# A change to a kernel

A Trainium2 kernel in raw Bass. Each change is traced through the code before it is run; then its result is given, and at the end why.

## The inputs

From the reference program:

~~~python
kernel_name = 'mk_adaln_d1_jaxref_r8_2d99ca'
_drawn_inputs = setup_inputs
def setup_inputs(seed: int=0):
    np.random.seed(seed)
    _w = jnp.asarray
    def _L0_attn_setup():
        import jax, jax.numpy as jnp
        import numpy as np
        B, S, D = (2, 256, 128)
        H = 16
        DK = 128
        DV = 128
        EPS = 1e-05
        key = jax.random.key(seed)
        k1, k2, k3, k4 = jax.random.split(key, 4)
        x = jax.random.normal(k1, (B, S, D), dtype=jnp.float32)
        Wq = jax.random.normal(k2, (DK, D), dtype=jnp.float32) * 0.02
        Wk = jax.random.normal(k3, (DK, D), dtype=jnp.float32) * 0.02
        Wv = jax.random.normal(k4, (DV, D), dtype=jnp.float32) * 0.02
        return {'x': x, 'Wq': Wq, 'Wk': Wk, 'Wv': Wv}
    _L0_attn_in = _L0_attn_setup()
    def _L0_ffn_setup():
        import jax, jax.numpy as jnp
        import numpy as np
        B, S, D, H, E, K = (2, 256, 128, 256, 8, 2)
        key = jax.random.key(seed)
        ks = jax.random.split(key, 8)
        s_in = 1.0 / np.sqrt(D)
        s_hid = 1.0 / np.sqrt(H)
        return {'x': jax.random.normal(ks[0], (B, S, D), dtype=jnp.float32), 'w1': jax.random.normal(ks[1], (E, D, H), dtype=jnp.float32) * s_in, 'b1': jax.random.normal(ks[2], (E, H), dtype=jnp.float32) * 0.01, 'w2': jax.random.normal(ks[3], (E, D, H), dtype=jnp.float32) * s_in, 'b2': jax.random.normal(ks[4], (E, H), dtype=jnp.float32) * 0.01, 'w3': jax.random.normal(ks[5], (E, H, D), dtype=jnp.float32) * s_hid, 'b3': jax.random.normal(ks[6], (E, D), dtype=jnp.float32) * 0.01, 'gate_w': jax.random.normal(ks[7], (D, E), dtype=jnp.float32) * s_in}
    _L0_ffn_in = _L0_ffn_setup()
    _L0_c = _w((lambda *s: np.random.randn(*s).astype(np.float32) * 0.05)(16, 128))
    _L0_wmod = _w((lambda *s: np.random.randn(*s).astype(np.float32) * 0.05)(128, 6 * 128) * 128 ** (-0.5))
    _d = {'L0_attn_x': _L0_attn_in['x'], 'L0_attn_Wq': _L0_attn_in['Wq'], 'L0_attn_Wk': _L0_attn_in['Wk'], 'L0_attn_Wv': _L0_attn_in['Wv'], 'L0_ffn_w1': _L0_ffn_in['w1'], 'L0_ffn_b1': _L0_ffn_in['b1'], 'L0_ffn_w2': _L0_ffn_in['w2'], 'L0_ffn_b2': _L0_ffn_in['b2'], 'L0_ffn_w3': _L0_ffn_in['w3'], 'L0_ffn_b3': _L0_ffn_in['b3'], 'L0_ffn_gate_w': _L0_ffn_in['gate_w'], 'L0_c': _L0_c, 'L0_wmod': _L0_wmod}
    _x0 = _d['L0_attn_x']
    _d['L0_attn_x'] = jax.random.normal(jax.random.fold_in(jax.random.key(seed), 1), (16, 512, 128), dtype=_x0.dtype)
    del _x0
    return _d
def setup_inputs(seed=0):
    import zlib
    import numpy as np
    out = dict(_drawn_inputs(seed))
    spreads = {}
    factors = {'L0_attn_Wq': 8.0,
     'L0_attn_Wk': 8.0,
     'L0_attn_Wv': 8.0,
     'L0_ffn_b1': 50.381,
     'L0_ffn_b2': 53.035,
     'L0_ffn_b3': 30.673}
    for name, (base, spread) in spreads.items():
        noise = np.random.default_rng([zlib.crc32(name.encode()), seed]).standard_normal(out[name].shape)
        drawn = base * np.exp(spread * noise) if base else spread * noise
        out[name] = jnp.asarray(drawn.astype(out[name].dtype))
    for name, factor in factors.items():
        out[name] = (out[name] * factor).astype(out[name].dtype)
    return out
~~~

## The kernel

This version passes the check below. Parts that the changes do not touch are left out, as marked.

~~~python
from contextlib import ExitStack
import numpy as np
import concourse.bass as bass
from concourse import mybir
F32 = mybir.dt.float32
BF16 = mybir.dt.bfloat16
F32R = mybir.dt.float32r
U32 = mybir.dt.uint32
I32 = mybir.dt.int32
ALU = mybir.AluOpType
ACT = mybir.ActivationFunctionType
AX_X = mybir.AxisListType.X
P = 128
NB, S, D = 16, 512, 128
HEADS, DK = 16, 8
G = D // DK
TOK = S // HEADS
PARTS = 3
Q_SLOTS = ((0, 3, 0), (3, 2, 1), (5, 1, 2))
K_SLOTS = (0, 3), (3, 2), (5, 1)
ROWS = 6 * DK
HALF = 64
N8 = HEADS // 2
# ... lines 24 to 26 left out
LOADS = 2 * len(Q_SLOTS)
MOVES = 2
PAIR = 2 * TOK
MCOLS = 32
BUFS = 3
TT = S // P
# ... lines 33 to 35 left out
GROUPS = ((0, 12), (12, 16))
BLK = 512
BT = BLK // P
BLOCKS = [((last - first) * S * 2 + E * (BLK - 1)) // BLK for first, last in GROUPS]
CAPS = [(last - first) * S + BLK for first, last in GROUPS]
# ... lines 41 to 44 left out
IDLE_TOKEN = 2 * NB * S
# ... lines 46 to 51 left out
DMA = 16
FRONT = ("x_turn", "q", "k", "v")
def misc_uses(b):
    uses = [
        (1, "max_rows", b - 1, 1), (5, "h_turn", b - 3, 0), (7, "logits", b - 3, 0), (12, "pos", b - 3, 0), (8, "mean", b - 2, 0),
        (9, "max_rows", b, 0), (10, "var", b - 2, 0), (15, "z_turn", b - 2, 0),
    ]
    uses += [(q, what, b + 2, 0) for q, what in ((3, "x_turn"), (4, "q"), (6, "k"), (11, "v"))]
# ... lines 60 to 66 stand in the diff
    return sorted(u for u in uses if 0 <= u[2] < NB)
def misc_table():
    order = [("x_turn", 0, 0), ("q", 0, 0), ("k", 0, 0), ("v", 0, 0)]
    for b in range(NB + 1):
        order += [u[1:] for u in misc_uses(b)]
    order += [
        ("pos", 13, 0), ("z_turn", 14, 0), ("h_turn", 14, 0), ("logits", 14, 0), ("mean", 15, 0), ("pos", 14, 0),
        ("var", 15, 0), ("z_turn", 15, 0), ("h_turn", 15, 0), ("logits", 15, 0), ("pos", 15, 0), ("count", 1, 0),
# ... lines 75 to 77 left out
def misc_index(what, b, g=0):
    return MISC[(what, b, g)]
# ... lines 80 to 83 left out
def build(nc, x, wqT, wkT, wvT, w1, b1T, w2, b2T, w3, b3, gate_w, cT, wmod, out):
    ctx = ExitStack()
    with ctx:
        def sb(name, shape, dt=F32):
            return ctx.enter_context(nc.sbuf_tensor(name, shape, dt))
        def sem(name):
# ... lines 90 to 97 stand in the diff
        inv_dram = dram("inv_dram", [2, G, S])
        x2_dram = dram("x2_dram", [NB, S, D])
        mod_dram = dram("mod_dram", [NB, 3 * D])
        b3_dram = dram("b3_dram", [E, PARTS, D], BF16)
        rows_dram = dram("rows_dram", [SPARE + IDLE * BLK, WIDE])
        y2_dram = dram("y2_dram", [IDLE_TOKEN + IDLE * BLK, D])
# ... lines 104 to 108 left out
        before = sb("before", [P, P])
        ones = sb("ones", [P, P])
        ones_bf = sb("ones_bf", [PARTS, P], BF16)
# ... lines 112 to 128 left out
        v_land = sb("v_land", [P, HEADS * 4, DK])
        Vt = sb("Vt", [P, 2, HEADS * 4, 2 * DK])
        probs = sb("probs", [P, 8, S])
        x_in = sb("x_in", [P, TT, D])
        x_stats = sb("x_stats", [P, TT, 6])
        x_mv = sb("x_mv", [P, TT, 2])
        x_ve = sb("x_ve", [P, TT])
        x_rstd = sb("x_rstd", [P, TT])
        x_shift = sb("x_shift", [P, TT])
        x_norm = sb("x_norm", [P, TT, D])
        hT = sb("hT", [P, S])
        q_f = sb("q_f", [P, S])
        k_f = sb("k_f", [P, S])
        v_f = sb("v_f", [P, TT, D])
        q_rest = sb("q_rest", [P, S])
        k_rest = sb("k_rest", [P, S])
        q_parts = sb("q_parts", [P, PARTS, S], BF16)
        k_parts = sb("k_parts", [P, PARTS, S], BF16)
        neg_max = sb("neg_max", [P, 2, 2, MCOLS // 2])
        max_rest = sb("max_rest", [P, 2, MCOLS // 2])
        max_parts = sb("max_parts", [P, 2, PARTS, MCOLS // 2], BF16)
        max_rows = sb("max_rows", [PARTS * MCOLS, P], BF16)
        o_sb = sb("o_sb", [P, 2, S])
# ... lines 152 to 154 left out
        h_back = sb("h_back", [P, S])
        x_back = sb("x_back", [P, TT, D])
        den_inv = sb("den_inv", [P, S])
        attn = sb("attn", [P, S])
        y = sb("y", [P, S])
# ... lines 160 to 169 left out
        z = sb("z", [P, S])
        x2_out = sb("x2_out", [P, TT, D])
        mod_all = sb("mod_all", [P, 2, 3, D])
        f_stats = sb("f_stats", [P, TT, 6])
        f_mv = sb("f_mv", [P, TT, 2])
        f_ve = sb("f_ve", [P, TT])
        f_rstd = sb("f_rstd", [P, TT])
        f_shift = sb("f_shift", [P, TT])
        f_norm = sb("f_norm", [P, TT, D])
        f_scaled = sb("f_scaled", [P, TT, D])
        rows = sb("rows", [P, 2, 2, TT, WIDE])
        h2T = sb("h2T", [P, S])
# ... lines 182 to 213 left out
        with ExitStack() as attention:
            for i in range(BUFS):
                Qt.append(attention.enter_context(nc.sbuf_tensor(f"Qt{i}", [P, N8, S], BF16)))
                Kt.append(attention.enter_context(nc.sbuf_tensor(f"Kt{i}", [P, N8, S], BF16)))
# ... lines 218 to 222 left out
        b3_parts = Kt[1][0:E].rearrange("p n q -> p (n q)")[:, 0:PARTS * D].rearrange("e (i c) -> e i c", i=PARTS)
# ... lines 224 to 227 left out
        b3_in = [sb(f"b3_in{i}", [PARTS, D], BF16) for i in range(RING)]
# ... lines 229 to 238 left out
        bank = [ctx.enter_context(nc.psum_tensor(f"bank{i}", [P, S], F32)) for i in range(8)]
# ... lines 240 to 266 left out
        s_misc_full = sem("s_misc_full")
# ... lines 268 to 272 left out
        s_x_rstd = sem("s_x_rstd")
        s_x_shift = sem("s_x_shift")
        s_x_norm = sem("s_x_norm")
        s_h_stored = sem("s_h_stored")
        s_split_q = [sem(f"s_split_q{i}") for i in range(4)]
        s_split_k = [sem(f"s_split_k{i}") for i in range(4)]
        s_q_stored = sem("s_q_stored")
        s_k_stored = sem("s_k_stored")
        s_v_stored = sem("s_v_stored")
        s_q_landed = sem("s_q_landed")
        s_k_landed = sem("s_k_landed")
        s_v_relaid = sem("s_v_relaid")
        s_v_loaded = sem("s_v_loaded")
        s_a = sem("s_a")
        s_max = sem("s_max")
        s_split_max = [sem(f"s_split_max{i}") for i in range(4)]
        s_max_moved = sem("s_max_moved")
# ... lines 290 to 308 left out
        s_y_shift = sem("s_y_shift")
# ... lines 310 to 317 left out
        s_f_rstd = sem("s_f_rstd")
        s_f_shift = sem("s_f_shift")
        s_f_norm = sem("s_f_norm")
        s_f_scaled = sem("s_f_scaled")
# ... lines 322 to 365 left out
        def has(b, first, last):
            return not isinstance(b, int) or first <= b <= last
# ... lines 368 to 379 left out
        def split(eng, src, rest, parts, done, k):
            eng.tensor_copy(parts[:, 0], src).then_inc(done[0], 1)
            eng.wait_ge(done[0], k + 1)
            eng.tensor_tensor(rest, src, parts[:, 0], ALU.subtract).then_inc(done[1], 1)
# ... lines 384 to 386 left out
            eng.tensor_tensor(parts[:, 2], rest, parts[:, 1], ALU.subtract).then_inc(done[3], 1)
# ... lines 388 to 392 left out
        def _(sp):
# ... lines 394 to 398 left out
            def x_load(b):
                if later(b):
                    wait_apart(sp, s_x_norm, TT * b)
                sp.dma_start(x_in[:], x[b].rearrange("(t p) c -> p t c", p=P)).then_inc(s_x_in, DMA)
            def front_store(b, what):
                if what == "x_turn":
                    wait_apart(sp, s_misc_read, misc_index("x_turn", b) + 1)
# ... lines 406 to 420 stand in the diff
                    sp.wait_ge(s_v_loaded, b * 4 * DMA)
                    sp.dma_start(v_dram.rearrange("(t p) c -> p t c", p=P), v_f[:]).then_inc(s_v_stored, DMA)
            def q_load(b):
                buf = b % BUFS
                if b >= BUFS:
                    sp.wait_ge(s_b, (b - BUFS + 1) * STEPS)
                elif b:
                    sp.wait_ge(s_w_rest, 2)
                sp.wait_ge(s_q_stored, (b + 1) * PARTS * DMA)
                for a in range(2):
# ... lines 431 to 437 stand in the diff
                buf = b % BUFS
                if b >= BUFS:
                    sp.wait_ge(s_b, (b - BUFS + 1) * STEPS)
                elif b == 0:
                    sp.wait_ge(s_clear, 3)
                else:
                    sp.wait_ge(s_clear_odd, 2 * b)
                    sp.wait_ge(s_b3_stored, DMA)
                sp.wait_ge(s_k_stored, (b + 1) * PARTS * DMA)
                for a in range(2):
# ... lines 448 to 454 stand in the diff
                    wait_apart(sp, s_v_relaid, b)
                sp.wait_ge(s_v_stored, (b + 1) * DMA)
                for g in range(4):
                    sp.dma_start(
                        v_land[32 * g:32 * g + TOK].rearrange("p (n i) d -> p n (i d)", n=HEADS),
                        v_dram.rearrange("(n p) (g w) -> g p n w", p=TOK, g=4)[g]).then_inc(s_v_loaded, DMA)
            def back_load(b, par):
# ... lines 462 to 467 left out
                for a in range(2):
                    for i in range(2):
                        row = 32 * (a + 2 * i)
                        sp.dma_start(den[HALF * a:HALF * a + HALF, TOK * i:TOK * i + TOK],
                                     o_dram[par, row + DK].rearrange("j (g s) -> j g s", s=TOK))\
                            .then_inc(s_den, DMA)
                for a in range(2):
                    for i in range(2):
                        row = 32 * (a + 2 * i)
                        sp.dma_start(num[:, 2 * a + i],
                                     o_dram[par, row:row + DK].rearrange("d j (g s) -> g d j s", s=TOK))\
# ... lines 479 to 482 left out
            def inv_load(b, par):
                sp.wait_ge(s_inv_stored, (b + 1) * DMA)
                sp.dma_start(den_inv[:], inv_dram[par].rearrange("(g o) s -> g o s", o=1).broadcast_to([G, DK, S]))\
                   .then_inc(s_back, DMA)
            def x_back_load(b):
                if later(b):
                    wait_apart(sp, s_misc_read, misc_index("z_turn", b - 1) + 1)
                sp.dma_start(x_back[:], x[b].rearrange("(t p) c -> p t c", p=P)).then_inc(s_x_back, DMA)
            def x2_store(b):
                wait_apart(sp, s_misc_read, misc_index("z_turn", b) + 1)
                sp.dma_start(x2_dram[b].rearrange("(t p) c -> p t c", p=P), x2_out[:]).then_inc(s_x2_stored, DMA)
            def mod_load(f):
# ... lines 495 to 498 left out
                sp.dma_start(mod_all[:, f % 2].rearrange("p j c -> p (j c)"), mod_dram[f:f + 1]
                             .broadcast_to([P, 3 * D])).then_inc(s_mod_all[f % 2], DMA)
# ... lines 501 to 511 left out
            def group_ready(g):
                for par in range(2):
                    count = sum(1 for f in range(GROUPS[g][1]) if f % 2 == par)
                    sp.wait_ge(s_scattered[par], 2 * TT * count * DMA)
# ... lines 516 to 529 left out
            def result_load(b):
# ... lines 531 to 535 left out
                sp.dma_start(gb_in[:, b % 2], mod_dram[b:b + 1, 2 * D:3 * D].broadcast_to([P, D]))\
# ... lines 537 to 540 left out
                sp.dma_start(y2_in[:, b % 2].rearrange("p t k c -> p t (k c)"),
                             y2_dram[2 * S * b:2 * S * (b + 1)].rearrange("(t p k) c -> p t (k c)", p=P, k=2))\
                    .then_inc(s_y2_in[b % 2], DMA)
# ... lines 544 to 582 stand in the diff
                    idle_fill(2 * b - 1)
            x_load(0)
            for dst, src in ((w_raw[0], w1), (w_raw[1], w2)):
# ... lines 586 to 592 left out
            front_store(0, "x_turn")
            x_load(1)
            front_store(0, "q")
            front_store(0, "k")
            q_load(0)
            k_load(0)
            front_store(0, "v")
            v_load(0)
# ... lines 601 to 633 left out
        def _(pool):
# ... lines 635 to 665 left out
            def split_q(b):
                wait_apart(pool, s_misc_read, misc_index("q", b) + 1)
                if later(b):
                    wait_apart(pool, s_q_stored, b * PARTS * DMA)
                split(pool, q_f[:], q_rest[:], q_parts, s_split_q, b)
            def split_k(b):
                wait_apart(pool, s_misc_read, misc_index("k", b) + 1)
                if later(b):
                    wait_apart(pool, s_k_stored, b * PARTS * DMA)
                split(pool, k_f[:], k_rest[:], k_parts, s_split_k, b)
            def split_max(b, side):
                n = 2 * b + side
                pool.wait_ge(s_max, (n + 1) * STEPS // 2)
                if n:
                    pool.wait_ge(s_misc_full, misc_index("max_rows", (n - 1) // 2, (n - 1) % 2) + 1)
                split(pool, neg_max[:, side], max_rest[:], max_parts[:].rearrange("p a i n -> p i a n"), s_split_max, n)
            def relay_v(b, par):
                wait_apart(pool, s_v_loaded, (b + 1) * 4 * DMA)
                if later(b, 2):
                    wait_apart(pool, s_pv, (b - 1) * QUADS)
                pool.tensor_copy(Vt[:, par, :, 0:DK], v_land[:]).then_inc(s_v_relaid, 1)
# ... lines 687 to 698 stand in the diff
            def y_normal(b):
                pool.wait_ge(s_y_rstd, b + 1)
                if b:
                    pool.wait_ge(s_z, b)
                pool.tensor_tensor(y_scale[:], mod[:, 2, b:b + 1], y_rstd[:], ALU.mult).then_inc(s_y_scale, 1)
                pool.wait_ge(s_y_scale, b + 1)
                if b:
                    pool.wait_ge(s_misc_full, misc_index("z_turn", b - 1) + 1)
                pool.tensor_scalar(z[:], y[:], y_mean[:], y_scale[:], ALU.subtract, ALU.mult).then_inc(s_z, 1)
            def add_h(b):
                pool.wait_ge(s_back, (b + 1) * 6 * DMA)
                for a in range(2):
                    half = slice(S // 2 * a, S // 2 * (a + 1))
                    pool.tensor_tensor(attn[:, half].rearrange("p (j i s) -> p j i s", j=4, i=2),
                                       num[:, 2 * a:2 * a + 2].rearrange("p i (j s) -> p j i s", s=TOK),
                                       den_inv[:, half].rearrange("p (j i s) -> p j i s", j=4, i=2), ALU.mult)\
# ... lines 715 to 718 left out
                pool.tensor_tensor(y[:], attn[:], h_back[:], ALU.add).then_inc(s_y, 1)
            def front_power(f):
                pool.wait_ge(s_f_ve, f + 1)
# ... lines 722 to 734 stand in the diff
                                   ALU.mult).then_inc(s_f_scaled, 1)
                pool.wait_ge(s_f_scaled, f + 1)
                if f >= 2:
# ... lines 738 to 740 left out
                for k in range(2):
                    pool.tensor_tensor(rows[:, par, k, :, 0:D], f_scaled[:],
                                       mod_all[:, par, 0].unsqueeze(1).broadcast_to([P, TT, D]), ALU.add)\
                        .then_inc(s_h_row, 1)
                tokens(f)
            def tokens(f):
                if f >= NB - 2:
                    pool.wait_ge(s_scattered[f % 2], 2 * TT * (f // 2) * DMA)
                for k in range(2):
                    pool.iota(rows[:, f % 2, k, :, AT_TOKEN].bitcast(I32), [[2 * P, TT]], base=2 * S * f + k,
# ... lines 751 to 757 left out
            def front_hits(f):
# ... lines 759 to 761 left out
                if f:
                    pool.wait_ge(s_misc_full, misc_index("pos", f - 1) + 1)
# ... lines 764 to 789 left out
                                            rows[:, f % 2, k, t], None).then_inc(s_scattered[f % 2], DMA)
            def stage(b, par):
                if has(b, 1, NB):
# ... lines 793 to 798 stand in the diff
                    front_rows(b - 3)
                if b in (1, 2):
                    idle_rows(2 * b - 2)
                if b == 0:
# ... lines 803 to 809 stand in the diff
                    add_h(b - 2)
                if has(b, 1, NB - 3):
# ... lines 812 to 814 left out
                if has(b, 0, NB - 1):
# ... lines 816 to 818 left out
                    split_k(2)
                if has(b, 3, NB):
# ... lines 821 to 829 stand in the diff
                    scatter(b - 3, 0)
            x_power(0)
            pool.wait_ge(s_x_rstd, 1)
# ... lines 833 to 849 left out
            def piece(n):
                steps = {
                    0: lambda: (front_slots(NB - 3), scatter(NB - 3, 0)), 1: lambda: (front_power(NB - 2), scatter(NB - 3, 1)),
                    2: lambda: add_h(NB - 1), 3: lambda: tokens(NB - 2), 5: lambda: front_hits(NB - 2),
                    7: lambda: (front_slots(NB - 2), scatter(NB - 2, 0)), 8: lambda: scatter(NB - 2, 1),
                    9: lambda: y_power(NB - 1), 11: lambda: front_power(NB - 1), 12: lambda: tokens(NB - 1),
# ... lines 856 to 864 left out
        def _(dve):
# ... lines 866 to 870 left out
            def modulation():
# ... lines 872 to 876 left out
                link(dve.tensor_scalar(mod_sign[:], gates, 0.0, 2.0, ALU.is_ge, ALU.mult))
                link(dve.tensor_scalar(mod_sign[:], mod_sign[:], 1.0, None, ALU.subtract))
                link(dve.tensor_tensor(mod_abs[:], mod_sign[:], gates, ALU.mult))
                link(dve.tensor_scalar(mod_abs[:], mod_abs[:], 0.25, None, ALU.max))
                dve.tensor_tensor(gates, mod_sign[:], mod_abs[:], ALU.mult).then_inc(s_mod, 1)
# ... lines 882 to 889 left out
            def front_stats(b, tiles):
                if tiles[0] == 0:
                    dve.wait_ge(s_x_in, (b + 1) * DMA)
                    if b >= 2:
                        dve.wait_ge(s_x_norm, TT * b)
                for t in tiles:
                    dve.bn_stats(x_stats[:, t], x_in[:, t]).then_inc(s_x_stats, 1)
            def front_shift(b):
                dve.wait_ge(s_x_rstd, b + 1)
                if b:
                    dve.wait_ge(s_x_norm, TT * b)
                dve.scalar_tensor_tensor(x_shift[:], x_mv[:, :, 0], -1.0, x_rstd[:], ALU.mult, ALU.mult)\
                    .then_inc(s_x_shift, 1)
# ... lines 903 to 924 left out
            def end_dev(b):
                dve.wait_ge(s_misc_full, misc_index("mean", b) + 1)
# ... lines 927 to 929 left out
                dve.wait_ge(s_misc_read, misc_index("mean", b) + 1)
                dve.tensor_tensor(y_dev[:], y_mv[:, 0:1], y_mean[:], ALU.subtract).then_inc(s_y_dev, 1)
                dve.wait_ge(s_y_dev, b + 1)
                dve.tensor_tensor(y_dev2[:], y_dev[:], y_dev[:], ALU.mult).then_inc(s_y_dev2, 1)
                dve.wait_ge(s_y_dev2, b + 1)
                dve.tensor_tensor(y_sq[:], y_dev2[:], y_mv[:, 1:2], ALU.add).then_inc(s_y_sq, 1)
            def end_var(b):
                dve.wait_ge(s_misc_full, misc_index("var", b) + 1)
                dve.tensor_scalar(y_ve[:], misc[:, 0:1], EPS, None, ALU.add).then_inc(s_misc_read, 1)
            def end_shift(b):
                dve.wait_ge(s_y_rstd, b + 1)
                if later(b):
                    dve.wait_ge(s_z, b)
                dve.tensor_tensor(y_scale[:], mod[:, 2, bass.ds(b, 1)], y_rstd[:], ALU.mult).then_inc(s_y_scale, 1)
                dve.wait_ge(s_y_scale, b + 1)
                dve.scalar_tensor_tensor(y_shift[:], y_mean[:], -1.0, y_scale[:], ALU.mult, ALU.mult)\
                    .then_inc(s_y_shift, 1)
            def end_x2(b):
                dve.wait_ge(s_misc_full, misc_index("z_turn", b) + 1)
                if later(b):
                    dve.wait_ge(s_x2_stored, b * DMA)
                    dve.wait_ge(s_f_norm, TT * b)
# ... lines 952 to 954 left out
            def front_x2(f):
                dve.wait_ge(s_misc_read, misc_index("z_turn", f) + 1)
                for t in range(TT):
                    dve.bn_stats(f_stats[:, t], x2_out[:, t]).then_inc(s_f_stats, 1)
                if f:
                    dve.wait_ge(s_f_norm, TT * f)
                aggregate(f_stats, f_mv, f_ve, f, s_f_stats, s_f_mv, s_f_ve)
            def front_rows(f):
                par = f % 2
                dve.wait_ge(s_f_norm, TT * (f + 1))
                dve.wait_ge(s_mod_all[par], (f // 2 + 1) * DMA)
                dve.tensor_tensor(f_scaled[:], f_norm[:], mod_all[:, par, 1].unsqueeze(1).broadcast_to([P, TT, D]),
                                  ALU.mult).then_inc(s_f_scaled, 1)
                dve.wait_ge(s_f_scaled, f + 1)
                dve.wait_ge(s_scattered[par], 2 * TT * (f // 2) * DMA)
                dve.tensor_tensor(rows[:, par, 0, :, 0:D], f_scaled[:],
                                  mod_all[:, par, 0].unsqueeze(1).broadcast_to([P, TT, D]), ALU.add).then_inc(s_h_row, 1)
            def front_shift2(f):
                dve.wait_ge(s_f_rstd, f + 1)
                dve.scalar_tensor_tensor(f_shift[:], f_mv[:, :, 0], -1.0, f_rstd[:], ALU.mult, ALU.mult).then_inc(s_f_shift, 1)
            def front_top(f):
                dve.wait_ge(s_misc_full, misc_index("logits", f) + 1)
                dve.tensor_copy(logits[:].rearrange("p t e -> p (t e)"), misc[:, 0:TT * E]).then_inc(s_misc_read, 1)
                dve.wait_ge(s_misc_read, misc_index("logits", f) + 1)
# ... lines 979 to 983 left out
                dve.tensor_tensor(top_gap[:], top[:, :, 0], top[:, :, 1], ALU.subtract).then_inc(s_gap, 1)
            def front_pick(f):
                dve.wait_ge(s_top, TT * (f + 1))
                dve.tensor_tensor(tied[:], logits[:].unsqueeze(1).broadcast_to([P, 2, TT, E]),
                                  top[:, :, 0:2].rearrange("p t k -> p k t").unsqueeze(3).broadcast_to([P, 2, TT, E]),
                                  ALU.is_equal).then_inc(s_tied, 1)
                codes = code8[:].unsqueeze(1).broadcast_to([P, TT, E])
                dve.wait_ge(s_tied, f + 1)
                dve.tensor_tensor(coded[:], tied[:], code8[:].unsqueeze(1).unsqueeze(1).broadcast_to([P, 2, TT, E]),
                                  ALU.mult).then_inc(s_coded, 1)
                if f:
                    dve.wait_ge(s_hits, f)
                for k in range(2):
# ... lines 997 to 999 left out
                    dve.tensor_tensor(pick[:, k], best[:, k].unsqueeze(2).broadcast_to([P, TT, E]), codes,
                                      ALU.is_equal).then_inc(s_pick, 1)
                    if k == 0:
                        dve.wait_ge(s_pick, 2 * f + 1)
                        dve.scalar_tensor_tensor(coded[:, 1], pick[:, 0], -2.0 * E, coded[:, 1], ALU.mult, ALU.add)                            .then_inc(s_coded, 1)
            def front_score(f):
# ... lines 1006 to 1012 left out
                dve.tensor_tensor(score[:, 1], gap_exp[:], score[:, 0], ALU.mult).then_inc(s_score, 1)
            def front_place(f):
                dve.wait_ge(s_misc_full, misc_index("pos", f) + 1)
                dve.tensor_tensor(placed[:], pick[:], misc[:, 0:TT * E].rearrange("p (t e) -> p t e", e=E)
                                  .unsqueeze(1).broadcast_to([P, 2, TT, E]), ALU.mult).then_inc(s_misc_read, 1)
                dve.wait_ge(s_misc_read, misc_index("pos", f) + 1)
# ... lines 1019 to 1021 left out
            def table(g):
# ... lines 1023 to 1028 left out
                dve.wait_ge(s_misc_full, misc_index("count", g) + 1)
# ... lines 1030 to 1032 left out
                dve.tensor_tensor(n_f[:], misc[0:1, 0:E], region[0:1, g], ALU.subtract).then_inc(s_misc_read, 1)
                dve.wait_ge(s_misc_read, misc_index("count", g) + 1)
# ... lines 1035 to 1037 left out
                put(dve.tensor_tensor(upto_all[:], first_e[:], blocks_f[:].unsqueeze(1).broadcast_to([1, E, E]), ALU.mult))
                put(dve.tensor_reduce(upto[:], upto_all[:], AX_X, ALU.add))
                put(dve.scalar_tensor_tensor(jump[:], blocks_f[:], -float(BLK), jump_base[:, g], ALU.mult, ALU.add))
                put(dve.tensor_tensor(passed[:, 0:nb], block_no[:, 0:nb].unsqueeze(2).broadcast_to([1, nb, E]),
                                      upto[:].unsqueeze(1).broadcast_to([1, nb, E]), ALU.is_ge))
# ... lines 1043 to 1045 left out
                put(dve.tensor_tensor(jumped[:, 0:nb], passed[:, 0:nb], jump[:].unsqueeze(1).broadcast_to([1, nb, E]),
                                      ALU.mult))
                put(dve.tensor_reduce(block_at_f[:, 0:nb], jumped[:, 0:nb], AX_X, ALU.add))
                put(dve.scalar_tensor_tensor(block_at_f[:, 0:nb], block_no[:, 0:nb], float(BLK), block_at_f[:, 0:nb],
                                             ALU.mult, ALU.add))
                put(dve.tensor_scalar(block_at[g][:, 0:nb], block_at_f[:, 0:nb], float(BASES[g]), None, ALU.add))
                assert step[0] == TABLE * (g + 1)
            def stage(b, par):
                for r in range(QUADS):
                    if b == NB and r == 4:
                        table(0)
                    top, pick, score = (12, 12, 15) if b == NB else (8, 9, 11)
                    stats, dev, var = (10, 13, 15) if b == NB else (7, 9, 11)
# ... lines 1059 to 1064 stand in the diff
                            front_pick(b - 3)
                        if r == score:
                            front_score(b - 3)
                        if r == 13 and b < NB:
                            front_place(b - 3)
# ... lines 1070 to 1080 stand in the diff
                        if r == stats:
                            end_stats(b - 2)
                        if r == dev:
# ... lines 1084 to 1089 stand in the diff
                        end_x2(b - 2)
            def first_front():
                modulation()
                front_stats(0, range(TT))
                aggregate(x_stats, x_mv, x_ve, 0, s_x_stats, s_x_mv, s_x_ve)
                front_shift(0)
# ... lines 1096 to 1098 left out
            dve.wait_ge(s_misc_read, misc_index("q", 0) + 1)
            split(dve, q_f[:], q_rest[:], q_parts, s_split_q, 0)
            dve.wait_ge(s_misc_read, misc_index("k", 0) + 1)
            split(dve, k_f[:], k_rest[:], k_parts, s_split_k, 0)
            front_stats(1, range(TT))
            aggregate(x_stats, x_mv, x_ve, 1, s_x_stats, s_x_mv, s_x_ve)
            for k in range(2):
                dve.wait_ge(s_w_first, k + 1)
                at = slice(HID * k, HID * (k + 1))
                dve.tensor_tensor(w12_parts[:, :, 1, at], w_raw[k], w12_parts[:, :, 0, at].bitcast(F32), ALU.subtract)\
                    .then_inc(s_w_rest, 1)
            front_shift(1)
            over_stages(dve, stage)
            def piece(n):
                steps = {
                    0: lambda: (front_place(NB - 3), end_inv(NB - 1)), 1: lambda: (end_x2(NB - 2), front_x2(NB - 2)),
                    2: lambda: front_shift2(NB - 2), 3: lambda: (front_rows(NB - 2), end_stats(NB - 1)),
                    5: lambda: (front_top(NB - 2), front_pick(NB - 2)), 6: lambda: (front_score(NB - 2), end_dev(NB - 1)),
                    7: lambda: front_place(NB - 2), 8: lambda: end_var(NB - 1), 10: lambda: end_shift(NB - 1),
                    11: lambda: (end_x2(NB - 1), front_x2(NB - 1)), 12: lambda: front_shift2(NB - 1),
# ... lines 1119 to 1126 left out
            def rest(n):
# ... lines 1128 to 1130 left out
                dve.tensor_tensor(ht_rest[n % 2][:], ht_bank[:], ht_first[n % 2][:].bitcast(F32), ALU.subtract)\
                    .then_inc(s_ht_rest, 1)
            def gate(n, c):
# ... lines 1134 to 1137 left out
                dve.scalar_tensor_tensor(hidden[n % 2][:, c], up_value[c][:], w3b_cur[n % 3][:, HC * D + HC + c:HC * D + HC + c + 1],
                                         gate_act[c], ALU.add, ALU.mult).then_inc(s_hid, 1)
            def weigh(n):
# ... lines 1141 to 1143 left out
                dve.tensor_tensor(y_rows[n % Y_RING][:], y_bank[:].rearrange("p (t c) -> p t c", t=BT),
                                  row_in[n % RING][:, :, AT_W:AT_W + 1].broadcast_to([P, BT, D]), ALU.mult)\
                    .then_inc(s_y_row, 1)
            def finish(b):
# ... lines 1148 to 1154 left out
                dve.tensor_tensor(y_gated, y_sum, gb_in[:, b % 2].unsqueeze(1).broadcast_to([P, TT, D]), ALU.mult)\
# ... lines 1156 to 1175 left out
        def _(act):
# ... lines 1177 to 1179 left out
            def evacuate(what, b, g=0):
                act.wait_ge(s_misc_full, misc_index(what, b, g) + 1)
                if what == "x_turn":
                    if later(b):
                        act.wait_ge(s_h_stored, b * DMA)
                    ins = act.activation(hT[:], misc[:], ACT.Identity, bias=mod[:, 0, bass.ds(b, 1)],
                                         scale=mod[:, 1, bass.ds(b, 1)])
# ... lines 1187 to 1198 left out
                if what == "max_rows":
                    if g or later(b):
                        act.wait_ge(s_max_moved, (2 * b + g) * MOVES * DMA)
                    ins = act.activation(max_rows[:], misc_bf[0:PARTS * MCOLS, 0:P], ACT.Copy)
                if what == "h_turn":
                    if later(b):
                        act.wait_ge(s_misc_full, misc_index("logits", b - 1) + 1)
                    ins = act.activation(h2T[:], misc[:], ACT.Copy)
                ins.then_inc(s_misc_read, 1)
            def front_norm(b, tiles):
                if tiles[0] == 0:
                    act.wait_ge(s_x_shift, b + 1)
                    if later(b):
                        act.wait_ge(s_misc_full, misc_index("x_turn", b - 1) + 1)
                for t in tiles:
# ... lines 1214 to 1220 stand in the diff
            def max_move(b, side):
                act.wait_ge(s_misc_read, misc_index("max_rows", b, side) + 1)
                for a in range(2):
                    row, at = HALF * a + ROWS, PARTS * MCOLS // 2 * a
                    act.dma_start(Qt[b % BUFS][row:row + PARTS, 4 * side:4 * side + 4]
                                  .rearrange("i n (c p) -> i (n c) p", p=P),
                                  max_rows[at:at + PARTS * MCOLS // 2]).then_inc(s_max_moved, DMA)
# ... lines 1228 to 1243 left out
                act.dma_start(o_dram[b % 2, :, g], o_sb[:, g % 2]).then_inc(s_o_stored[g % 2], DMA)
            def front_gap(f):
                act.wait_ge(s_gap, f + 1)
# ... lines 1247 to 1257 stand in the diff
                    for q, what, ub, g in misc_uses(b):
                        if q == r - 1 and what == "max_rows":
                            max_move(ub, g)
                    done = r - 1 + QUADS - LAG
                    if 1 <= r <= LAG + 1 and done % 4 == 0 and has(b, 1, NB):
                        o_store(b - 1, done // 4 - 1)
                for r in range(QUADS):
                    before(r)
                    if r < LAG and has(b, 1, NB):
                        exps(b - 1, r + QUADS - LAG, lambda: halfway(r))
                    elif r >= LAG and has(b, 0, NB - 1):
# ... lines 1269 to 1271 left out
                    if r <= LAG and (r + QUADS - LAG) % 4 == 0 and has(b, 1, NB):
                        copy_o(b - 1, (r + QUADS - LAG) // 4 - 1)
            front_norm(0, range(TT))
            for what in ("x_turn", "q", "k", "v"):
# ... lines 1276 to 1279 left out
            front_norm(1, range(TT))
            over_stages(act, stage)
            def piece(n):
                steps = {
                    3: lambda: front_norm2(NB - 2), 4: lambda: row_copy(NB - 2),
                    5: lambda: evacuate("h_turn", NB - 2), 6: lambda: front_gap(NB - 2), 11: lambda: end_z(NB - 1),
                    13: lambda: front_norm2(NB - 1), 14: lambda: row_copy(NB - 1),
                    15: lambda: evacuate("h_turn", NB - 1), 16: lambda: front_gap(NB - 1),
# ... lines 1288 to 1298 stand in the diff
            def first(n):
                act.wait_ge(s_ht, n + 1)
                if n >= 2:
# ... lines 1302 to 1317 left out
            def silu(n, c):
# ... lines 1319 to 1323 left out
                act.activation(gate_act[c], up_gate[c][:], ACT.Silu, bias=w3b_cur[n % 3][:, HC * D + c:HC * D + c + 1])\
# ... lines 1325 to 1343 left out
        def _(pe):
# ... lines 1345 to 1355 left out
            def fill(what, b, g=0):
                n = misc_index(what, b, g)
                if n:
                    pe.wait_ge(s_misc_read, n)
                if what == "x_turn":
                    pe.wait_ge(s_x_norm, TT * (b + 1))
                    for t in range(TT):
                        ins = pe.transpose(misc[:, P * t:P * t + P], x_norm[:, t], ident[:])
# ... lines 1364 to 1370 left out
                if what == "max_rows":
                    pe.wait_ge(s_split_max[3], 2 * b + g + 1)
                    ins = pe.transpose(misc_bf[0:PARTS * MCOLS, 0:P], max_parts[:].rearrange("p a i n -> p (a i n)"),
# ... lines 1374 to 1397 left out
                if what == "count":
                    pe.wait_ge(s_ahead, (TT + 1) * GROUPS[b][1])
                    ins = pe.matmul(misc[:, 0:E], ones[:], in_all[:, b], start=True, stop=True)
                ins.then_inc(s_misc_full, 1)
            def pass_a(b, r, h):
                g, c = r // 4, r % 4
                a, n = head(g, h)
                first = HALF * a
                m = b * STEPS + 4 * r + h
                if r + h == 0:
                    pe.wait_ge(s_q_landed, (b + 1) * LOADS * DMA)
                    pe.wait_ge(s_k_landed, (b + 1) * LOADS * DMA)
                if m >= 3:
                    pe.wait_ge(s_max, m - 2)
                pe.matmul(score_a[m % 3][:], Qt[b % BUFS][first:first + ROWS, n, P * c:P * c + P],
                          Kt[b % BUFS][first:first + ROWS, n], start=True, stop=True).then_inc(s_a, 1)
            def pass_b(b, j, k):
# ... lines 1415 to 1422 left out
                pe.matmul(score_b[m % 3][:], Kt[b % BUFS][first:first + ROWS + PARTS, n, P * c:P * c + P],
                          Qt[b % BUFS][first:first + ROWS + PARTS, n], start=True, stop=True).then_inc(s_b, 1)
            def values(b, par, j):
# ... lines 1426 to 1431 left out
                for h in range(4):
                    a, n = head(g, h)
                    ins = pe.matmul(pv_bank[32 * h:32 * h + 2 * DK, :], Vt[:, par, 4 * (N8 * a + n) + c],
# ... lines 1435 to 1437 left out
            def stage(b, par):
                for r in range(QUADS):
                    for h in range(4):
                        if has(b, 0, NB - 1):
                            pass_a(b, r, h)
                        if r < LAG and has(b, 1, NB):
                            pass_b(b - 1, r + QUADS - LAG, h)
                        if r >= LAG and has(b, 0, NB - 1):
# ... lines 1446 to 1450 left out
                    if r <= LAG and has(b, 1, NB):
                        values(b - 1, 1 - par, r + QUADS - LAG - 1)
                    if r > LAG and has(b, 0, NB - 1):
                        values(b, par, r - LAG - 1)
            for what in ("x_turn", "q", "k", "v"):
                fill(what, 0)
            over_stages(pe, stage)
            def piece(n):
                steps = {
# ... lines 1460 to 1463 left out
                    18: lambda: fill("count", 1),
# ... lines 1465 to 1531 left out
~~~

## The check

Each version is built for the chip and then run in the instruction-level simulator with its race detector on. The run must end, and the outputs must be finite and agree with the reference within bounds. A version can fail by a data race, a semaphore race, a deadlock, NaN or inf, wrong values, a read of memory that it has not written, or a refusal by the build. The simulator fills memory that was never written with NaN and refuses most reads of bytes that still belong to an earlier tile.

## Change 1, to the kernel above

~~~diff
--- before.py
+++ after.py
@@ -60,7 +60,7 @@
     if b == 0:
         uses = [u for u in uses if u[2] == 0]
         uses += [(q, what, 1, 0) for q, what in enumerate(FRONT)]
-        uses += [(q, what, 2, 0) for q, what in zip((6, 7, 8, 11), FRONT)]
+        uses += [(q, what, 2, 0) for q, what in zip((7, 8, 10, 11), FRONT)]
     if b == NB:
         uses = [(1, "max_rows", b - 1, 1), (3, "count", 0, 0), (9, "h_turn", b - 3, 0), (11, "logits", b - 3, 0),
                 (12, "mean", b - 2, 0), (14, "var", b - 2, 0)]
@@ -90,8 +90,8 @@
             return ctx.enter_context(nc.semaphore(name))
         def dram(name, shape, dt=F32):
             return nc.dram_tensor(name, shape, dt, kind="Internal").ap()
-        q_dram = dram("q_dram", [PARTS, DK, HEADS, G, TOK], BF16)
-        k_dram = dram("k_dram", [PARTS, DK, HEADS, G, TOK], BF16)
+        q_dram = dram("q_dram", [2, PARTS, DK, HEADS, G, TOK], BF16)
+        k_dram = dram("k_dram", [2, PARTS, DK, HEADS, G, TOK], BF16)
         v_dram = dram("v_dram", [S, D])
         h_dram = dram("h_dram", [NB, D, S])
         o_dram = dram("o_dram", [2, P, 4, S])
@@ -406,15 +406,17 @@
                     sp.dma_start(h_dram[b], hT[:]).then_inc(s_h_stored, DMA)
                 if what == "q":
                     sp.wait_ge(s_split_q[3], b + 1)
-                    sp.wait_ge(s_q_landed, b * LOADS * DMA)
+                    if b >= 2:
+                        sp.wait_ge(s_q_landed, (b - 1) * LOADS * DMA)
                     for i in range(PARTS):
-                        sp.dma_start(q_dram[i].rearrange("d n g s -> g d n s"),
+                        sp.dma_start(q_dram[b % 2, i].rearrange("d n g s -> g d n s"),
                                      q_parts[:, i].rearrange("c (n s) -> c n s", s=TOK)).then_inc(s_q_stored, DMA)
                 if what == "k":
                     sp.wait_ge(s_split_k[3], b + 1)
-                    sp.wait_ge(s_k_landed, b * LOADS * DMA)
+                    if b >= 2:
+                        sp.wait_ge(s_k_landed, (b - 1) * LOADS * DMA)
                     for i in range(PARTS):
-                        sp.dma_start(k_dram[i].rearrange("d n g s -> g d n s"),
+                        sp.dma_start(k_dram[b % 2, i].rearrange("d n g s -> g d n s"),
                                      k_parts[:, i].rearrange("c (n s) -> c n s", s=TOK)).then_inc(s_k_stored, DMA)
                 if what == "v":
                     sp.wait_ge(s_misc_read, misc_index("v", b) + 1)
@@ -431,7 +433,7 @@
                     for slot, count, part in Q_SLOTS:
                         row = HALF * a + DK * slot
                         sp.dma_start(Qt[buf][row:row + DK * count].rearrange("r n q -> r (n q)"),
-                                     q_dram[part:part + 1, :, N8 * a:N8 * a + N8]
+                                     q_dram[b % 2, part:part + 1, :, N8 * a:N8 * a + N8]
                                      .rearrange("i d n g s -> i d (n g s)")
                                      .broadcast_to([count, DK, N8 * S])).then_inc(s_q_landed, DMA)
             def k_load(b):
@@ -448,7 +450,7 @@
                     for slot, count in K_SLOTS:
                         row = HALF * a + DK * slot
                         sp.dma_start(Kt[buf][row:row + DK * count].rearrange("r n q -> r (n q)"),
-                                     k_dram[0:count, :, N8 * a:N8 * a + N8]
+                                     k_dram[b % 2, 0:count, :, N8 * a:N8 * a + N8]
                                      .rearrange("j d n g s -> (j d) (n g s)")).then_inc(s_k_landed, DMA)
             def v_load(b):
                 if later(b):
@@ -544,39 +546,39 @@
             def f_store(b):
                 sp.wait_ge(s_fin, b + 1)
                 sp.dma_start(out[b].rearrange("(t p) c -> p t c", p=P), y_out[:, b % 2]).then_inc(s_out[b % 2], DMA)
-            def front(b):
-                for what in FRONT:
-                    front_store(b, what)
-            def loads(b):
-                q_load(b)
-                v_load(b)
-                k_load(b)
             def stage(b, par):
                 if b == 0:
                     x_load(2)
-                    front(1)
-                    loads(1)
+                    for what in FRONT:
+                        front_store(1, what)
+                    q_load(1)
+                    k_load(1)
+                    v_load(1)
                 if has(b, 2, NB + 1):
                     x_back_load(b - 2)
                 if has(b, 3, NB + 2):
                     x2_store(b - 3)
                     mod_load(b - 3)
-                if has(b, 1, NB - 2):
-                    q_load(b + 1)
-                    v_load(b + 1)
-                if has(b, 0, NB - 4):
-                    x_load(b + 3)
                 if has(b, 2, NB + 1):
                     inv_store(b - 2, par)
                     inv_load(b - 2, par)
                 if has(b, 1, NB - 2):
+                    q_load(b + 1)
                     k_load(b + 1)
+                if has(b, 0, NB - 4):
+                    x_load(b + 3)
                 if b == NB:
                     idle_store(0)
                 if b in (1, 2):
                     idle_fill(2 * b - 2)
                 if has(b, 0, NB - 3):
-                    front(b + 2)
+                    front_store(b + 2, "x_turn")
+                    front_store(b + 2, "q")
+                    front_store(b + 2, "k")
+                if has(b, 1, NB - 2):
+                    v_load(b + 1)
+                if has(b, 0, NB - 3):
+                    front_store(b + 2, "v")
                 if has(b, 1, NB):
                     back_load(b - 1, 1 - par)
                 if b in (1, 2):
@@ -687,12 +689,6 @@
             def x_power(b):
                 pool.wait_ge(s_x_ve, b + 1)
                 pool.tensor_tensor(x_rstd[:], x_ve[:], neg_half[:], ALU.pow).then_inc(s_x_rstd, 1)
-            def x_normal(b):
-                pool.wait_ge(s_x_rstd, b + 1)
-                pool.wait_ge(s_misc_full, misc_index("x_turn", b - 1) + 1)
-                for t in range(TT):
-                    pool.tensor_scalar(x_norm[:, t], x_in[:, t], x_mv[:, t, 0:1], x_rstd[:, t:t + 1],
-                                       ALU.subtract, ALU.mult).then_inc(s_x_norm, 1)
             def y_power(b):
                 pool.wait_ge(s_misc_read, misc_index("var", b) + 1)
                 pool.tensor_tensor(y_rstd[:], y_ve[:], neg_half[:, 0:1], ALU.pow).then_inc(s_y_rstd, 1)
@@ -722,13 +718,6 @@
                 pool.tensor_tensor(f_rstd[:], f_ve[:], neg_half[:], ALU.pow).then_inc(s_f_rstd, 1)
             def front_rows(f):
                 par = f % 2
-                front_power(f)
-                pool.wait_ge(s_f_rstd, f + 1)
-                pool.tensor_tensor(f_shift[:], f_mv[:, :, 0], f_rstd[:], ALU.mult).then_inc(s_f_shift, 1)
-                pool.wait_ge(s_f_shift, f + 1)
-                for t in range(TT):
-                    pool.tensor_scalar(f_norm[:, t], x2_out[:, t], f_rstd[:, t:t + 1], f_shift[:, t:t + 1],
-                                       ALU.mult, ALU.subtract).then_inc(s_f_norm, 1)
                 pool.wait_ge(s_f_norm, TT * (f + 1))
                 pool.wait_ge(s_mod_all[par], (f // 2 + 1) * DMA)
                 pool.tensor_tensor(f_scaled[:], f_norm[:], mod_all[:, par, 1].unsqueeze(1).broadcast_to([P, TT, D]),
@@ -793,6 +782,8 @@
                     split_max(b - 1, 1)
                 if has(b, 0, NB - 1):
                     relay_v(b, par)
+                if has(b, 3, NB):
+                    front_power(b - 3)
                 if has(b, 4, NB):
                     scatter(b - 4, 1)
                 if has(b, 3, NB):
@@ -803,7 +794,6 @@
                     split_q(1)
                     split_k(1)
                     x_power(2)
-                    x_normal(2)
                 if has(b, 1, NB - 3):
                     split_q(b + 2)
                 if has(b, 2, NB + 1):
@@ -821,9 +811,9 @@
                     front_hits(b - 3)
                 if has(b, 0, NB - 4):
                     x_power(b + 3)
-                    x_normal(b + 3)
                 if has(b, 2, NB + 1):
                     y_power(b - 2)
+                if b == NB:
                     y_normal(b - 2)
                 if has(b, 3, NB - 1):
                     front_slots(b - 3)
@@ -1059,6 +1049,8 @@
                     if has(b, 3, NB):
                         if r == 0:
                             front_x2(b - 3)
+                        if r == 2:
+                            front_shift2(b - 3)
                         if r == top:
                             front_top(b - 3)
                         if r == pick:
@@ -1070,11 +1062,15 @@
                     if b == 0 and r == 2:
                         front_stats(2, range(TT))
                         aggregate(x_stats, x_mv, x_ve, 2, s_x_stats, s_x_mv, s_x_ve)
+                    if b == 0 and r == 5:
+                        front_shift(2)
                     if has(b, 0, NB - 4):
                         if r in (8, 9):
                             front_stats(b + 3, range(2 * (r - 8), 2 * (r - 8) + 2))
                         if r == 10:
                             aggregate(x_stats, x_mv, x_ve, b + 3, s_x_stats, s_x_mv, s_x_ve)
+                        if r == 13:
+                            front_shift(b + 3)
                     if has(b, 2, NB + 1):
                         if r == 2:
                             end_inv(b - 2)
@@ -1084,6 +1080,8 @@
                             end_dev(b - 2)
                         if r == var:
                             end_var(b - 2)
+                        if r == 13 and b < NB:
+                            end_shift(b - 2)
                     if has(b, 0, NB - 1):
                         maxima(b, r)
                     if r == 15 and has(b, 2, NB - 1):
@@ -1214,7 +1212,7 @@
                     act.activation(x_norm[:, t], x_in[:, t], ACT.Identity, bias=x_shift[:, t:t + 1],
                                    scale=x_rstd[:, t:t + 1]).then_inc(s_x_norm, 1)
             def end_z(b):
-                act.wait_ge(s_y_shift, 1)
+                act.wait_ge(s_y_shift, b + 1 if b < NB - 1 else NB - 1)
                 if later(b):
                     act.wait_ge(s_misc_full, misc_index("z_turn", b - 1) + 1)
                 act.activation(z[:], y[:], ACT.Identity, bias=y_shift[:], scale=y_scale[:]).then_inc(s_z, 1)
@@ -1247,11 +1245,26 @@
                 if f:
                     act.wait_ge(s_score, 3 * f)
                 act.activation(gap_exp[:], top_gap[:], ACT.Exp, scale=-1.0).then_inc(s_gap_exp, 1)
+            def front_norm2(f):
+                act.wait_ge(s_f_shift, f + 1)
+                if f:
+                    act.wait_ge(s_f_scaled, f)
+                for t in range(TT):
+                    act.activation(f_norm[:, t], x2_out[:, t], ACT.Identity, bias=f_shift[:, t:t + 1],
+                                   scale=f_rstd[:, t:t + 1]).then_inc(s_f_norm, 1)
             def stage(b, par):
                 def before(r):
                     for q, what, ub, g in misc_uses(b):
                         if q == r - 1 and what in ("x_turn", "q", "k", "v", "max_rows", "h_turn"):
                             evacuate(what, ub, g)
+                    if r == 3 and has(b, 3, NB):
+                        front_norm2(b - 3)
+                    if r == 6 and b == 0:
+                        front_norm(2, range(TT))
+                    if r in (14, 15) and has(b, 0, NB - 4):
+                        front_norm(b + 3, range(2 * (r - 14), 2 * (r - 14) + 2))
+                    if r == 14 and has(b, 2, NB - 1):
+                        end_z(b - 2)
                     if r == (13 if b == NB else 10) and has(b, 3, NB):
                         front_gap(b - 3)
                 def halfway(r):
@@ -1288,11 +1301,6 @@
                 }
                 if n in steps:
                     steps[n]()
-            def front_norm2(f):
-                act.wait_ge(s_f_shift, f + 1)
-                for t in range(TT):
-                    act.activation(f_norm[:, t], x2_out[:, t], ACT.Identity, bias=f_shift[:, t:t + 1],
-                                   scale=f_rstd[:, t:t + 1]).then_inc(s_f_norm, 1)
             def row_copy(f):
                 act.wait_ge(s_h_row, 2 * f + 1)
                 act.activation(rows[:, f % 2, 1, :, 0:D], rows[:, f % 2, 0, :, 0:D], ACT.Copy).then_inc(s_h_row, 1)
~~~

### Trace

1. The hunks, in order.
- `misc_uses(0)`: turns of batch 2 move from 6, 7, 8, 11 to 7, 8, 10, 11.
- `q_dram`, `k_dram`: a leading axis of 2.
- `front_store`: q and k index `b % 2`; the landed wait goes from `b * LOADS * DMA` to `(b - 1) * LOADS * DMA`, only for `b >= 2`.
- `q_load`, `k_load`: read `b % 2`.
- SP `stage`: `inv_store`/`inv_load` precede `q_load`, `k_load`; `x_load` follows; `v_load` sits between the k and v stores.
- Pool: `x_normal` and the norm part of `front_rows` leave; `front_power(b - 3)` is added; `y_normal` runs only at `b == NB`.
- DVE: `front_shift2` at r=2, `front_shift` at 5 and 13, `end_shift` at 13.
- ACT: `front_norm`, `front_norm2`, `end_z` join the stages; the `s_y_shift` target changes.

2. Misc turns in stage 0. The order becomes x_turn 2 (7), q 2 (8), max_rows 0 (9), k 2 (10), v 2 (11). `front_norm(2)` precedes ACT r=6 and needs DVE `front_shift(2)` at r=5, which needs Pool `x_power(2)` after `split_k(1)`. The k turn of batch 1 is filled at 2 and evacuated at r=3. The fill of x_turn 2 at 7 waits `s_x_norm` 12, which ACT has produced. The max_rows fill needs `split_max(0, 0)`. Its line is left out, but the printed `split_k(2)` stands at or after that block. No cycle is shown.

3. x normalisation handed to ACT. Could `x_power(3)` overwrite `x_rstd` under ACT's read for batch 2? `x_power` waits `s_x_ve`; the statistics behind it come after `dve.wait_ge(s_x_norm, TT * b)`, 12 for b=3. `x_mv` and `x_shift` are behind the same wait, and `x_load(3)` waits 12 for `x_in`. For b=15, stage 12 produces counts 61 to 64, and the fill waits 64. Closed.

4. f normalisation. `front_power(f)` waits `s_f_ve`, produced after `s_f_norm >= TT * f`, so ACT has finished with the old `f_rstd` and `f_shift`. ACT waits `s_f_scaled, f` before overwriting `f_norm`. The shift is now negative and added, the same value as before. Stage 16 handles f=13 and the pieces 14 and 15. Closed.

5. End of a batch. Stages 2 to 15 call `end_shift` and `end_z` for 0 to 13, giving `s_y_shift` 14, `s_y_scale` 14, `s_z` 14. Pool `y_normal(14)` raises `s_y_scale` and `s_z` to 15 but leaves `s_y_shift` at 14. Piece 10 raises `s_y_shift` to 15, and `end_z(15)` waits `NB - 1` = 15. The writers of `y_scale` are separated by `s_z` waits. DVE r=13 waits for `y_power`, which needs `end_var` at r=11; ACT r=14 follows and z_turn fills at 15. `add_h`'s wait before writing `y` is in left-out lines. Counts agree.

6. v. Stage 0 issues `v_load(1)` before `front_store(2, "v")`, which waits 2 * 4 * DMA. Stage b issues `v_load(b + 1)` before `front_store(b + 2, "v")`. `v_load(b + 1)` needs `relay_v(b)`, early in Pool's stage b. Closed.

7. q_dram space. A store for b overwrites the half of b-2, and its wait asks for the total of loads 0 to b-2, 96 each (LOADS 6, DMA 16). The number is right only if no later load can contribute to it. Question: can load n+1 be issued while load n is still in flight? The old wait before the store of b asked for `b * 96`, so it proved load b-1 landed before `q_load(b)`.

8. Load 1 against load 0. `q_load(1)` follows `front_store(1, "q")`, which waits `s_split_q[3]` 2. `split_q(1)` waits for the q turn of batch 1, filled by PE at 1 in stage 0, after `pe.wait_ge(s_q_landed, (b + 1) * LOADS * DMA)` with 96. Load 0 is ordered before load 1.

9. Middle trip, b=5. SP runs `inv_store(3)` before `q_load(6)`. That store depends on `end_inv(3)` at DVE r=2 of stage 5, after `maxima(5, 0)`, which consumes products of `pass_a(5, 0, 0)`. That pass waited 6 * 96. Load 5 is therefore ordered before load 6. This chain exists from stage 2, by `has(b, 2, NB + 1)`.

10. Stage 1. `inv_store`, `x_back_load` and `x2_store` are absent, so the first SP act is `q_load(2)`. Its waits are `s_w_rest` 2 (raised before the stages) and `s_q_stored` 3 * 48. The store of batch 2 in stage 0 waited only `(2 - 1) * 96` = 96, load 0 alone. Its `split_q(2)` comes from the q turn at 8 of PE's stage 0; PE first waits 192 in stage 1. The other stage 0 waits are on h, k, v and x work: `front_store(2, "k")` asks 96 of `s_k_landed`, `v_load` counts `s_v_loaded`, `x_load(3)` counts `s_x_norm`. None of them waits for load 1's count on `s_q_landed`.

11. Could SP's own issue order close it? The Trainium skill's DMA page says completion is not FIFO per issuing engine, and that two DMAs in flight sharing one semaphore can satisfy a wait with increments of the later one. So, with no wait on load 1's own count, the increments of loads 1 and 2 on `s_q_landed` above 96 may be unordered for the race detector. PE's wait for 192 in stage 1 can be met partly by load 2 in the race detector's account. The wait for 192 in `front_store(3, "q")`, which protects `q_dram[1]` from overwrite, is equally ambiguous. For k, `k_load(2)` also waits `s_clear_odd` 4 and `s_b3_stored`, whose producers are left out; the q case does not depend on them.

12. Weighing. The handovers between engines close on printed lines or on balanced counts. The fault is in the second trip of the q loads: the relaxed wait lost the ordering between load 1 and load 2, and the moved `inv_store` restores it only from stage 2. The wait is ambiguous before any stale bytes need appear, so the forecast is a semaphore race on `s_q_landed`. Left-out helpers such as `over_stages` leave some doubt.

Verdict before the run: it fails with a semaphore race (chance of passing: 27 in 100).

### Result

The version failed with a semaphore race.

~~~text
SemaphoreRace: PE (I-14679) waits for semaphore $142 s_q_landed >= 192, which can be met by SP (I-122) (incremented it to 112), SP (I-123) (incremented it to 128), SP (I-124) (incremented it to 144), SP (I-125) (incremented it to 160), SP (I-126) (incremented it to 176), SP (I-127) (incremented it to 192) and also by SP (I-162) (incremented it to 208), SP (I-163) (incremented it to 224), SP (I-164) (incremented it to 240), SP (I-165) (incremented it to 256), SP (I-166) (incremented it to 272), SP (I-167) (incremented it to 288): on hardware the wait may pass after either.
~~~

## Trying a fix

Step 10 holds: PE's 192 is load 1's total, met by I-122 to I-127, while I-162 to I-167 are load 2's six increments. While both loads count on `s_q_landed`, `q_load(2)` needs proof that load 1 landed. `k_load` lost the same proof; both get it at the load, covering every trip.

~~~diff
--- before.py
+++ after.py
@@ -429,4 +429,5 @@
                 elif b:
                     sp.wait_ge(s_w_rest, 2)
+                sp.wait_ge(s_q_landed, b * LOADS * DMA)
                 sp.wait_ge(s_q_stored, (b + 1) * PARTS * DMA)
                 for a in range(2):
@@ -446,4 +447,5 @@
                     sp.wait_ge(s_clear_odd, 2 * b)
                     sp.wait_ge(s_b3_stored, DMA)
+                sp.wait_ge(s_k_landed, b * LOADS * DMA)
                 sp.wait_ge(s_k_stored, (b + 1) * PARTS * DMA)
                 for a in range(2):
~~~

Before load b, SP now waits for 96 * b, all raised by loads already issued, so no cycle arises. Load 2's increments follow the completed 192, which makes the PE wait and the store waits unambiguous. The two halves of `q_dram` and `k_dram` and the early stores stay. The remaining risk is a second fault in the moved normalisation or in left-out lines that the first race hid; the traced counts balance, so a pass is likelier. Chance of passing: 82 in 100.

The patched version passed the check.

The run confirms that the two added waits clear the race; the patched version was not run on a chip. They cure the fault; if the chain of step 9 holds, they give up at most the overlap of loads 1 and 2. Two readings need a closer word. "load 1's total" is the total of loads 0 and 1. "`k_load` lost the same proof" holds for the wait of the k store, but that no other proof was left is unproven: `k_load(2)` also waits on `s_clear_odd`, whose producer is left out. The old wait in `front_store` would also mend it, undoing the relaxation.

## Why change 1 failed

The rule is in the message and in the Trainium skill's DMA page: DMAs in flight on one semaphore can fill each other's count, and completion is not FIFO per issuing engine. Before the change, the store's wait for `b * LOADS * DMA` kept the loads one at a time.

The trace in hindsight. The forecast of the trace was right. Steps 10 and 11 decided it, and their conclusions hold. One detail of step 10 is wrong: in its list of waits, `v_load` waits on `s_v_relaid` and `s_v_stored` and raises `s_v_loaded`, which `front_store` waits on for v. None of these counts is load 1's own count on `s_q_landed`. Steps 2 and 5 rested partly on left-out lines, the `split_max(0, 0)` call and the waits of `add_h`; step 9 relied on the bodies of `maxima`, `end_inv` and `inv_store`, also left out. The patched version keeps those stage orders, so its pass settles steps 2 and 5 for the simulator, with the added waits in place. It does not settle step 9, because the added waits order every pair of successive loads by themselves. Whether `s_k_landed` raced as well stays open: the message names only q, the producers of `s_clear_odd` are not printed, and both waits were added in one try.

To carry over. When a DMA buffer is doubled and its reuse wait relaxed by one batch, check whether that wait was also what kept two loads counting on one semaphore from being in flight together, especially in the first stages, where other ordering chains have not begun.
